# Seeding of the running maximum at the head of each sequence in the WKV scan, with its hand-off between GpSimd, ScalarE and VectorE

A Trainium2 kernel in raw Bass, reviewed for correctness before it was run.

## The reference

~~~python
import numpy as np
import jax
import jax.numpy as jnp
def _softmax(x, axis=-1):
    return jax.nn.softmax(x, axis=axis)
def _gelu(x):
    return jax.nn.gelu(x, approximate=True)
def _silu(x):
    return jax.nn.silu(x)
def _sigmoid(x):
    return jax.nn.sigmoid(x)
def _layernorm(x, axis=-1, eps=1e-05):
    m = jnp.mean(x, axis=axis, keepdims=True)
    v = jnp.var(x, axis=axis, keepdims=True)
    return (x - m) / jnp.sqrt(v + eps)
def _scatter_add(tgt, idx, src, axis=0):
    return tgt.at[idx].add(src)
def _segment_sum(src, seg, n):
    return jax.ops.segment_sum(src, seg, n)
kernel_name = 'mk_audio_tower_d1_tok_audfeat1024_r4_69e794'
def setup_inputs(seed: int=0):
    np.random.seed(seed)
    _w = jnp.asarray
    def _rec_inputs():
        import jax
        import jax.numpy as jnp
        _rk = jax.random.key(seed)
        x = 0.00021031 + 1.00007 * jax.random.normal(jax.random.fold_in(_rk, 1), (32, 750, 256), jnp.float32)
        return x
    x = _rec_inputs()
    def _L0_tok_setup():
        import jax, jax.numpy as jnp
        import numpy as np
        DB4_DEC_LO = np.array([-0.010597401784997278, 0.032883011666982945, 0.030841381835986965, -0.18703481171888114, -0.02798376941698385, 0.6308807679295904, 0.7148465705525415, 0.23037781330885523], dtype=np.float64)
        NUM_LEVELS = 2
        def _afb1d_low(y, h0):
            B, D, N = y.shape
            L = h0.shape[0]
            outsize = (N + L - 1) // 2
            p = 2 * (outsize - 1) - N + L
            yp = jnp.pad(y, ((0, 0), (0, 0), (p // 2, p - p // 2)))
            k = jnp.broadcast_to(h0[None, None, :], (D, 1, L))
            return jax.lax.conv_general_dilated(yp, k, window_strides=(2,), padding='VALID', dimension_numbers=('NCH', 'OIH', 'NCH'), feature_group_count=D)
        key = jax.random.key(seed)
        x = jax.random.normal(key, (8, 1024, 256), dtype=jnp.float32)
        h0 = jnp.asarray(DB4_DEC_LO[::-1].copy(), dtype=jnp.float32)
        return {'x': x, 'h0': h0}
    _L0_tok_all = _L0_tok_setup()
    _L0_tok_in = {k: v for k, v in _L0_tok_all.items() if k in ('h0',)}
    del _L0_tok_all
    def _L0_attn_setup():
        import jax, jax.numpy as jnp
        import numpy as np
        import math
        NEG_INF = -1e+38
        def wkv_scan(w, u, k, v):
            B, T, C = k.shape
            def step(carry, kv_t):
                a, b, pp = carry
                kt, vt = kv_t
                ww = u + kt
                q = jnp.maximum(pp, ww)
                e1 = jnp.exp(pp - q)
                e2 = jnp.exp(ww - q)
                y = (e1 * a + e2 * vt) / (e1 * b + e2)
                ww2 = pp + w
                q2 = jnp.maximum(ww2, kt)
                e1b = jnp.exp(ww2 - q2)
                e2b = jnp.exp(kt - q2)
                return ((e1b * a + e2b * vt, e1b * b + e2b, q2), y)
            init = (jnp.zeros((B, C), k.dtype), jnp.zeros((B, C), k.dtype), jnp.full((B, C), NEG_INF, k.dtype))
            kT = jnp.swapaxes(k, 0, 1)
            vT = jnp.swapaxes(v, 0, 1)
            _, ys = jax.lax.scan(step, init, (kT, vT))
            return jnp.swapaxes(ys, 0, 1)
        key = jax.random.key(seed)
        B, T, C = (16, 256, 256)
        k1, k2, k3, k4 = jax.random.split(key, 4)
        x = jax.random.normal(k1, (B, T, C), dtype=jnp.float32)
        scale = 0.02
        Wk = jax.random.normal(k2, (C, C), dtype=jnp.float32) * scale
        Wr = jax.random.normal(k3, (C, C), dtype=jnp.float32) * scale
        Wo = jax.random.normal(k4, (C, C), dtype=jnp.float32) * scale
        h = np.arange(C, dtype=np.float64)
        decay_speed = -5.0 + 8.0 * (h / (C - 1)) ** (0.7 + 1.3 * 1)
        zigzag = ((np.arange(C) + 1) % 3 - 1) * 0.5
        time_first = np.ones(C) * math.log(0.3) + zigzag
        return {'x': x, 'Wk': Wk, 'Wr': Wr, 'Wo': Wo, 'time_decay': jnp.asarray(decay_speed, dtype=jnp.float32), 'time_first': jnp.asarray(time_first, dtype=jnp.float32)}
    _L0_attn_all = _L0_attn_setup()
    _L0_attn_in = {k: v for k, v in _L0_attn_all.items() if k in ('Wk', 'Wr', 'Wo', 'time_decay', 'time_first')}
    del _L0_attn_all
    def _L0_ffn_setup():
        import jax, jax.numpy as jnp
        import numpy as np
        D_MODEL = 256
        D_FF = 1024
        NUM_EXPERTS = 8
        TOP_K = 2
        BATCH = 4
        SEQ = 512
        key = jax.random.key(seed)
        ks = jax.random.split(key, 8)
        s = 0.02
        x = jax.random.normal(ks[0], (BATCH, SEQ, D_MODEL), dtype=jnp.float32)
        router_w = jax.random.normal(ks[1], (D_MODEL, NUM_EXPERTS), dtype=jnp.float32) * s
        router_b = jnp.zeros((NUM_EXPERTS,), dtype=jnp.float32)
        W1 = jax.random.normal(ks[2], (NUM_EXPERTS, D_MODEL, D_FF), dtype=jnp.float32) * s
        b1 = jnp.zeros((NUM_EXPERTS, D_FF), dtype=jnp.float32)
        W2 = jax.random.normal(ks[3], (NUM_EXPERTS, D_FF, D_MODEL), dtype=jnp.float32) * s
        b2 = jnp.zeros((NUM_EXPERTS, D_MODEL), dtype=jnp.float32)
        return {'x': x, 'router_w': router_w, 'router_b': router_b, 'W1': W1, 'b1': b1, 'W2': W2, 'b2': b2}
    _L0_ffn_all = _L0_ffn_setup()
    _L0_ffn_in = {k: v for k, v in _L0_ffn_all.items() if k in ('router_w', 'router_b', 'W1', 'b1', 'W2', 'b2')}
    del _L0_ffn_all
    return {'x': x, 'L0_tok_h0': _L0_tok_in['h0'], 'L0_attn_Wk': _L0_attn_in['Wk'], 'L0_attn_Wr': _L0_attn_in['Wr'], 'L0_attn_Wo': _L0_attn_in['Wo'], 'L0_attn_time_decay': _L0_attn_in['time_decay'], 'L0_attn_time_first': _L0_attn_in['time_first'], 'L0_ffn_router_w': _L0_ffn_in['router_w'], 'L0_ffn_router_b': _L0_ffn_in['router_b'], 'L0_ffn_W1': _L0_ffn_in['W1'], 'L0_ffn_b1': _L0_ffn_in['b1'], 'L0_ffn_W2': _L0_ffn_in['W2'], 'L0_ffn_b2': _L0_ffn_in['b2']}
def reference(x, L0_tok_h0, L0_attn_Wk, L0_attn_Wr, L0_attn_Wo, L0_attn_time_decay, L0_attn_time_first, L0_ffn_router_w, L0_ffn_router_b, L0_ffn_W1, L0_ffn_b1, L0_ffn_W2, L0_ffn_b2):
    import jax
    import jax.numpy as jnp
    def _L0_tok_ref(x, h0):
        import jax, jax.numpy as jnp
        import numpy as np
        DB4_DEC_LO = np.array([-0.010597401784997278, 0.032883011666982945, 0.030841381835986965, -0.18703481171888114, -0.02798376941698385, 0.6308807679295904, 0.7148465705525415, 0.23037781330885523], dtype=np.float64)
        NUM_LEVELS = 2
        def _afb1d_low(y, h0):
            B, D, N = y.shape
            L = h0.shape[0]
            outsize = (N + L - 1) // 2
            p = 2 * (outsize - 1) - N + L
            yp = jnp.pad(y, ((0, 0), (0, 0), (p // 2, p - p // 2)))
            k = jnp.broadcast_to(h0[None, None, :], (D, 1, L))
            return jax.lax.conv_general_dilated(yp, k, window_strides=(2,), padding='VALID', dimension_numbers=('NCH', 'OIH', 'NCH'), feature_group_count=D)
        y = jnp.swapaxes(x, 1, 2)
        for _ in range(NUM_LEVELS):
            y = _afb1d_low(y, h0)
        return jnp.swapaxes(y, 1, 2)
    def _L0_attn_ref(x, Wk, Wr, Wo, time_decay, time_first):
        import jax, jax.numpy as jnp
        import numpy as np
        import math
        NEG_INF = -1e+38
        def wkv_scan(w, u, k, v):
            B, T, C = k.shape
            def step(carry, kv_t):
                a, b, pp = carry
                kt, vt = kv_t
                ww = u + kt
                q = jnp.maximum(pp, ww)
                e1 = jnp.exp(pp - q)
                e2 = jnp.exp(ww - q)
                y = (e1 * a + e2 * vt) / (e1 * b + e2)
                ww2 = pp + w
                q2 = jnp.maximum(ww2, kt)
                e1b = jnp.exp(ww2 - q2)
                e2b = jnp.exp(kt - q2)
                return ((e1b * a + e2b * vt, e1b * b + e2b, q2), y)
            init = (jnp.zeros((B, C), k.dtype), jnp.zeros((B, C), k.dtype), jnp.full((B, C), NEG_INF, k.dtype))
            kT = jnp.swapaxes(k, 0, 1)
            vT = jnp.swapaxes(v, 0, 1)
            _, ys = jax.lax.scan(step, init, (kT, vT))
            return jnp.swapaxes(ys, 0, 1)
        k = jnp.einsum('btc,hc->bth', x, Wk)
        r = jnp.einsum('btc,hc->bth', x, Wr)
        v = r
        w = -jnp.exp(time_decay)
        y = wkv_scan(w, time_first, k, v)
        out = jax.nn.sigmoid(r) * y
        return jnp.einsum('bth,ch->btc', out, Wo)
    def _L0_ffn_ref(x, router_w, router_b, W1, b1, W2, b2):
        import jax, jax.numpy as jnp
        import numpy as np
        D_MODEL = 256
        D_FF = 1024
        NUM_EXPERTS = 8
        TOP_K = 2
        BATCH = 4
        SEQ = 512
        logits = jnp.einsum('bsd,de->bse', x, router_w) + router_b
        topk_scores, topk_idx = jax.lax.top_k(logits, TOP_K)
        topk_gates = jax.nn.softmax(topk_scores, axis=-1)
        onehot = jax.nn.one_hot(topk_idx, NUM_EXPERTS, dtype=x.dtype)
        combine = jnp.einsum('bsk,bske->bse', topk_gates, onehot)
        combine_e = jnp.moveaxis(combine, -1, 0)
        def expert_step(acc, params):
            w1, bb1, w2, bb2, c = params
            h = jax.nn.relu(jnp.einsum('bsd,df->bsf', x, w1) + bb1)
            y = jnp.einsum('bsf,fd->bsd', h, w2) + bb2
            return (acc + y * c[..., None], None)
        out, _ = jax.lax.scan(expert_step, jnp.zeros_like(x), (W1, b1, W2, b2, combine_e))
        return out
    h = _L0_tok_ref(x, L0_tok_h0)
    h = h + _L0_attn_ref(_layernorm(h, axis=-1), L0_attn_Wk, L0_attn_Wr, L0_attn_Wo, L0_attn_time_decay, L0_attn_time_first)
    h = h + _L0_ffn_ref(_layernorm(h, axis=-1), L0_ffn_router_w, L0_ffn_router_b, L0_ffn_W1, L0_ffn_b1, L0_ffn_W2, L0_ffn_b2)
    return h
_drawn_inputs = setup_inputs
def setup_inputs(seed=0):
    import zlib
    import numpy as np
    out = dict(_drawn_inputs(seed))
    spreads = {'L0_ffn_router_b': (0.0, 0.1), 'L0_ffn_b1': (0.0, 0.1), 'L0_ffn_b2': (0.0, 0.1)}
    factors = {'L0_attn_Wk': 6.377, 'L0_attn_time_first': 61.648}
    for name, (base, spread) in spreads.items():
        noise = np.random.default_rng([zlib.crc32(name.encode()), seed]).standard_normal(out[name].shape)
        drawn = base * np.exp(spread * noise) if base else spread * noise
        out[name] = jnp.asarray(drawn.astype(out[name].dtype))
    for name, factor in factors.items():
        out[name] = (out[name] * factor).astype(out[name].dtype)
    return out
~~~

## The kernel before

This version produced NaN or inf:

~~~text
NonfiniteError: dt.float32@dl_set:[[768, 128], [1, 384]]_acted has 256 nonfinite elements, 0.5208333333333333%
~~~

Parts that the change does not touch are left out, as marked.

~~~python
from contextlib import ExitStack
import concourse.bass as bass
from concourse import mybir
ALU = mybir.AluOpType
ACT = mybir.ActivationFunctionType
F32 = mybir.dt.float32
F32R = mybir.dt.float32r
BF16 = mybir.dt.bfloat16
I32 = mybir.dt.int32
U32 = mybir.dt.uint32
AX = mybir.AxisListType
P = 128
B, T_IN, C = 32, 750, 256
TAPS = 8
T_MID = (T_IN + TAPS - 1) // 2
T = (T_MID + TAPS - 1) // 2
LEFT = TAPS - 2
NTOK = B * T
PAIRS = B // 2
HC = C // P
SEQ = 2 * HC
TP = T + 1
REST = T - P
K_FIRST = (4 * (P - 1) + 4) // P
K_REST = -(-(T_IN - (4 * P - 3 * LEFT)) // P)
STARTS = [P * n for n in range(K_FIRST)] + [T_IN - P * (K_REST - n) for n in range(K_REST)]
NKI = len(STARTS)
assert K_FIRST * P > 4 * (P - 1) + 3 and STARTS[K_FIRST] <= 4 * P - 3 * LEFT
KM, NKM = 126, 3
PAIR_TOK = 2 * T
E, FF = 8, 1024
FC = FF // P
TS = 384
R = TS // P
NT = (2 * NTOK + E * (TS - 1)) // TS
MAXT = NTOK // TS
REG = NTOK + TS
NC = NT + 1
ROW = C + 3
LIST = E * REG + TS
NOGRP = E * REG // R
WROW = 2 * FF + FC * C + FC
W2AT, B1AT = 2 * FF, 2 * FF + FC * C
NEG = -1e38
EPS = 1e-5
EMAX = 2.0 ** 54
CAP = 2.0 ** 55
BAND1, BAND2 = 2 * P + 2 * KM + LEFT, 4 * KM + 2 * T
TAP0 = P + 2 * (KM - 1)
TAPR = LEFT + KM - 1 + 2 * KM
# ... lines 51 to 62 left out
STEPS = 5
class Tables:
    def __init__(self, nc, ctx):
        def sb(name, shape, dt=F32):
            return ctx.enter_context(nc.sbuf_tensor(name, shape, dt))
        self.jcol_i, self.jcol = sb("jcol_i", [P, NC], I32), sb("jcol", [P, NC])
        self.lim_i = sb("lim_i", [P, MAXT], I32)
        self.part_i, self.part = sb("part_i", [P, R + 1], I32), sb("part", [P, R + 1])
        self.ej = sb("ej", [P, NC])
        self.table = sb("table", [P, NC, 3], U32)
        self.ident = sb("ident", [P, P])
def rounds(eng, body, until=PAIRS):
    def pairs(i):
        return [Pair((i - lag) // 2, (i - lag) % 2) if 0 <= i - lag < PAIRS else None for lag in range(STEPS)]
    ahead = STEPS // 2 + 1
    for i in range(2 * ahead):
        body(*pairs(i))
    with eng.Fori(1, until // 2 - ahead + 1) as n:
        for s in range(2):
            body(*(Pair(n + (ahead - 1 - (lag + 1 - s) // 2), (s - lag) % 2) for lag in range(STEPS)))
    for i in range(until, PAIRS + STEPS - 1):
        body(*pairs(i))
def tokens_to_experts(nc, x, taps, taps_down, wkT, wrT, woT, decay, first, rw, rb, out, rows, lists, tables):
    ctx = ExitStack()
    def sb(name, shape, dt=F32):
        return ctx.enter_context(nc.sbuf_tensor(name, shape, dt))
    def ps(name, n=1):
        return ctx.enter_context(nc.psum_tensor(name, [P, 512 * n], F32))
    def sem(name):
        return ctx.enter_context(nc.semaphore(name))
    with ctx:
        wk, wr, wo = sb("wk", [P, HC, C]), sb("wr", [P, HC, C]), sb("wo", [P, HC, C])
        rws, rbs = sb("rws", [P, HC, E]), sb("rbs", [P, E])
        dec, u = sb("dec", [P, HC]), sb("u", [P, HC])
        w, nw = sb("w", [P, HC]), sb("nw", [P, HC])
        wseq = sb("wseq", [P, SEQ, TP])
        diag = sb("diag", [P, P], I32)
        band1, band2 = sb("band1", [P, BAND1]), sb("band2", [P, BAND2])
        ident = tables.ident
        before, ones = sb("before", [P, P], BF16), sb("ones", [P, P], BF16)
        filt = sb("filt", [P, K_FIRST, P])
        filt_rest = sb("filt_rest", [P, K_REST, 2, P])
        eid_i, eid = sb("eid_i", [P, E], I32), sb("eid", [P, E])
        reg_i = sb("reg_i", [P, E], I32)
        ends = sb("region_ends", [P, E])
        tok_i, tok = sb("tok_i", [P, 4], I32), sb("tok", [P, 3])
        c_eps, c_pow, c_neg = sb("c_eps", [P, 3]), sb("c_pow", [P, 3]), sb("c_neg", [P, 3])
        zrow, nobody = sb("zrow", [P, R * C]), sb("nobody", [P, LIST // P], U32)
        xin = sb("xin", [P, 2, 2, NKI, C])
        h = sb("h", [P, 3 * PAIRS, C])
        st1, st2 = sb("st1", [P, 3, 6]), sb("st2", [P, 3, 6])
        mv1, mv2 = sb("mv1", [P, 3, 2]), sb("mv2", [P, 3, 2])
        ve1, rs1, mr1, nb1 = (sb(n, [P, 3]) for n in ("ve1", "rs1", "mr1", "nb1"))
        ve2, rs2, mr2, nb2 = (sb(n, [P, 3]) for n in ("ve2", "rs2", "mr2", "nb2"))
        xn = sb("xn", [P, 3, C])
        xnT = sb("xnT", [P, HC, PAIR_TOK])
        kpad = sb("kpad", [P, 2, SEQ, TP])
        v, er = sb("v", [P, 2, SEQ, T]), sb("er", [P, SEQ * T])
        pp = sb("pp", [P, SEQ, TP])
        dl = sb("dl", [P, SEQ, T])
        dist = sb("dist", [P, 2, SEQ, T])
        es, e2sv = sb("es", [P, 2, SEQ, TP]), sb("e2sv", [P, SEQ, TP])
        e1s, e2s = es[:, 0], es[:, 1]
        ey = sb("ey", [P, SEQ, T])
        sa, sb_ = sb("sa", [P, SEQ, TP]), sb("sbb", [P, SEQ, TP])
        t2, num = sb("t2", [P, SEQ, T]), sb("num", [P, SEQ * T])
        div = sb("div", [P, 2, SEQ * T])
        lnd, inv = sb("lnd", [P, 2, SEQ * T]), sb("inv", [P, 2, SEQ * T])
        oT = sb("oT", [P, HC, 3 * P])
        h1 = sb("h1", [P, 2, 3, C])
        xs = sb("xs", [P, 2, 3, ROW])
        x2T = sb("x2T", [P, HC, 3 * P])
        lg, eq, cand, oh1, lg2, cand2, oh2, place, pl1 = (
            sb(n, [P, 3, E]) for n in ("lg", "eq", "cand", "oh1", "lg2", "cand2", "oh2", "place", "pl1"))
        sel = sb("sel", [P, 3, E], BF16)
        m1, m2, i1, i2, dm, ed, ed1 = (sb(n, [P, 3]) for n in ("m1", "m2", "i1", "i2", "dm", "ed", "ed1"))
        slots, tid = sb("slots", [P, 2, 6], U32), sb("tid", [P, 2, 3], U32)
        jcol_i, jcol, lim_i, part_i, part = tables.jcol_i, tables.jcol, tables.lim_i, tables.part_i, tables.part
        ej, table, e_no = tables.ej, tables.table, eid
        cnt, nts, ends_t, start_t, onesE = (sb(n, [P, E]) for n in ("cnt", "nts", "ends_t", "start_t", "onesE"))
        grp_e = sb("grp_e", [P, E])
        more = sb("more", [P, E, MAXT])
        past, oh, pick = (sb(n, [P, NC, E]) for n in ("past", "oh", "pick"))
        ecl, grp, live, idx_f = (sb(n, [P, NC]) for n in ("ecl", "grp", "live", "idx_f"))
        conv_ps, wo_ps, kr_ps = ps("conv_ps", 2), ps("wo_ps", 2), [ps("kr_ps0"), ps("kr_ps1")]
        tp_ps, cnt_ps = ps("tp_ps"), ps("cnt_ps")
        x2_ps = tp_ps[:, 0:3 * P], wo_ps[:, 512:512 + 3 * P]
        lg_ps = cnt_ps[:, 0:24].rearrange("p (t e) -> p t e", e=E)
        rank_ps, tot_ps = cnt_ps[:, 32:56], cnt_ps[:, 64:72]
        params, loaded, tok_next = sem("params"), sem("loaded"), sem("tok_next")
        stats_seen, slots_seen, sp_seen, act_seen = sem("stats_seen"), sem("slots_seen"), sem("sp_seen"), sem("act_seen")
        tab = sem("tab")
        iotas, consts, bands, filt_done, ready = sem("iotas"), sem("consts"), sem("bands"), sem("filt_done"), sem("ready")
        setup_act, pads = sem("setup_act"), sem("pads")
        x_loaded = [sem("x_loaded0"), sem("x_loaded1")]
        h1_stored = [sem("h1_stored0"), sem("h1_stored1")]
        rows_stored = [sem("rows_stored0"), sem("rows_stored1")]
        listed = [sem("listed0"), sem("listed1")]
        zeroed = sem("zeroed")
        conv_done, h_taken = sem("conv_done"), sem("h_taken")
        ln1, ln2 = sem("ln1"), sem("ln2")
        rstd1, rstd2 = sem("rstd1"), sem("rstd2")
        xn_ready, t1_done, t1_taken = sem("xn_ready"), sem("t1_done"), sem("t1_taken")
        kr_done, kr_taken, er_ready = sem("kr_done"), sem("kr_taken"), sem("er_ready")
        diffs, clamped, exps, state = sem("diffs"), sem("clamped"), sem("exps"), sem("state")
        inv_ready, o_ready, wo_done = sem("inv_ready"), sem("o_ready"), sem("wo_done")
        xn2_ready, t2T_done, t2T_taken = sem("xn2_ready"), sem("t2T_done"), sem("t2T_taken")
        lg_done, route, gate_exp, rank_done = sem("lg_done"), sem("route"), sem("gate_exp"), sem("rank_done")
        N_LN1, N_LN2, N_DIFF, N_EXP, N_STATE, N_OUT, N_ROUTE, N_RSTD = 6, 7, 2, 3, 7, 3, 25, 4
        def tile_of_h(q, t):
            return h[:, bass.ds(q.at(3, t), 1), :].rearrange("p a c -> p (a c)")
        block = ctx.enter_context(nc.Block())
        @block.sync
        def _(sp):
            for dst, src, step in ((band1, taps, 2), (band2, taps_down, 1)):
                sp.dma_start(dst[0:KM, :], bass.AP(src.tensor, src.offset, [[step, KM], [1, dst.shape[1]]])).then_inc(bands, 16)
            sp.dma_start(dec[:, :], decay).then_inc(params, 16)
            sp.dma_start(u[:, :], first).then_inc(params, 16)
            def end_of_waits():
                sp.sem_inc(sp_seen, 1)
            def load(q):
                if not isinstance(q.g, int) or q.g:
                    sp.wait_ge(conv_done, q.at(1, -1))
                    end_of_waits()
                for b in range(2):
                    for lo, n in ((0, K_FIRST), (K_FIRST, K_REST)):
                        src = x[bass.ds(q.at(2, b), 1), STARTS[lo]:STARTS[lo] + n * P, :].rearrange("a (s p) c -> (a p) s c", p=P)
                        sp.dma_start(xin[:, q.s, b, lo:lo + n], src).then_inc(x_loaded[q.s], 16)
            load(Pair(0, 0))
            for dst, src in ((wk, wkT), (wr, wrT), (wo, woT), (rws, rw)):
                sp.dma_start(dst[:, :, :], src.rearrange("(k p) n -> p k n", p=P)).then_inc(loaded, 16)
            sp.dma_start(rbs[:, :], rb.rearrange("(a k) -> a k", a=1).partition_broadcast(P)).then_inc(loaded, 16)
            load(Pair(0, 1))
            sp.wait_ge(pads, 2)
            sp.dma_start(lists.rearrange("(p n) a -> p (n a)", p=P), nobody[:, :]).then_inc(zeroed, 16)
            sp.dma_start(rows[NTOK:NTOK + 1, :], zrow[0:1, 0:ROW]).then_inc(zeroed, 16)
            sp.dma_start(out[NTOK:NTOK + TS, :].rearrange("(p r) c -> p (r c)", p=P),
                         zrow[:, :]).then_inc(zeroed, 16)
            def put(q, dst, src, done):
                seq = dst[bass.ds(q.at(PAIR_TOK), PAIR_TOK), :].rearrange("(b t) c -> b t c", b=2)
                sp.dma_start(seq[:, 0:P, :].rearrange("b t c -> t b c"), src[:, q.s, 0:2, :]).then_inc(done[q.s], 16)
                for b in range(2):
                    sp.dma_start(seq[b, P:T, :], src[b * REST:(b + 1) * REST, q.s, 2, :]).then_inc(done[q.s], 16)
            def body(p0, p1, p2, p3, p4):
                if p3:
                    sp.wait_ge(ln2, p3.at(N_LN2, 1))
                    end_of_waits()
                    put(p3, out, h1, h1_stored)
                if p4:
                    sp.wait_ge(route, p4.at(N_ROUTE, 21))
                    end_of_waits()
                    put(p4, rows, xs, rows_stored)
                if p0 and not (isinstance(p0.g, int) and p0.g == PAIRS // 2 - 1):
                    load(Pair(p0.g + 1, p0.s))
            rounds(sp, body, PAIRS - 2)
            sp.wait_ge(zeroed, 48)
            for s in range(2):
                sp.wait_ge(h1_stored[s], 48 * (PAIRS // 2))
                sp.wait_ge(rows_stored[s], 48 * (PAIRS // 2))
                sp.wait_ge(listed[s], 96 * (PAIRS // 2))
        @block.gpsimd
        def _(pool):
            pool.iota(diag[:, :], [[1, P]], base=0, channel_multiplier=-1).then_inc(iotas, 1)
            pool.iota(eid_i[:, :], [[1, E]], base=0, channel_multiplier=0).then_inc(iotas, 1)
            pool.iota(reg_i[:, :], [[REG, E]], base=0, channel_multiplier=0).then_inc(iotas, 1)
            pool.iota(tok_i[:, 0:2], [[T, 2]], base=0, channel_multiplier=1).then_inc(iotas, 1)
            pool.iota(tok_i[:, 2:4], [[P - REST, 2]], base=P, channel_multiplier=1).then_inc(iotas, 1)
            pool.iota(jcol_i[:, :], [[1, NC]], base=0, channel_multiplier=0).then_inc(iotas, 1)
            pool.iota(lim_i[:, :], [[TS, MAXT]], base=0, channel_multiplier=0).then_inc(iotas, 1)
            pool.iota(part_i[:, 0:R], [[1, R]], base=0, channel_multiplier=R).then_inc(iotas, 1)
            pool.iota(part_i[:, R:R + 1], [[0, 1]], base=0, channel_multiplier=1).then_inc(iotas, 1)
            pool.memset(zrow[:, :], 0.0).then_inc(pads, 1)
            pool.memset(nobody[:, :], NTOK).then_inc(pads, 1)
            pool.memset(c_eps[:, :], EPS).then_inc(pads, 1)
            pool.memset(c_pow[:, :], -0.5).then_inc(pads, 1)
            pool.memset(c_neg[:, :], -1.0).then_inc(pads, 1)
            pool.memset(kpad[:, :, :, 0:1], NEG).then_inc(pads, 1)
            pool.memset(es[:, :, :, 0:1], 0.0).then_inc(pads, 1)
            pool.memset(e2sv[:, :, 0:1], 0.0).then_inc(pads, 1)
            pool.wait_ge(pads, 8)
            def rstd(q, stats, n, mv, ve, rs, mr, nb, done):
                pool.wait_ge(stats, q.at(n, n))
                pool.wait_ge(done, q.at(N_RSTD))
                pool.tensor_tensor(ve[:, :], mv[:, :, 1], c_eps[:, :], ALU.add).then_inc(done, 1)
                pool.wait_ge(done, q.at(N_RSTD, 1))
                pool.tensor_tensor(rs[:, :], ve[:, :], c_pow[:, :], ALU.pow).then_inc(done, 1)
                pool.wait_ge(done, q.at(N_RSTD, 2))
                pool.tensor_tensor(mr[:, :], mv[:, :, 0], rs[:, :], ALU.mult).then_inc(done, 1)
                pool.wait_ge(done, q.at(N_RSTD, 3))
                pool.tensor_tensor(nb[:, :], mr[:, :], c_neg[:, :], ALU.mult).then_inc(done, 1)
            def body(p0, p1, p2, p3, p4):
                if p3:
                    rstd(p3, ln2, N_LN2, mv2, ve2, rs2, mr2, nb2, rstd2)
                if p0:
                    pool.wait_ge(xn_ready, p0.at(3))
                    rstd(p0, ln1, N_LN1, mv1, ve1, rs1, mr1, nb1, rstd1)
                if p4:
                    pool.wait_ge(route, p4.at(N_ROUTE, 24))
                    pool.sem_inc(slots_seen, 1)
                    for c in range(6):
                        pool.indirect_dma_start(lists, bass.IndirectOffsetOnAxis(slots[:, p4.s, c:c + 1], 0),
                                                tid[:, p4.s, c % 3:c % 3 + 1], None).then_inc(listed[p4.s], 16)
            pool.wait_ge(zeroed, 48)
            rounds(pool, body)
        @block.scalar
        def _(act):
            act.preload_act_table_set("natural_log_exp_and_others")
            act.wait_ge(params, 32)
            act.activation(nw[:, :], dec[:, :], ACT.Exp).then_inc(setup_act, 1)
            act.wait_ge(consts, 11)
            def body(p0, p1, p2, p3, p4):
                if p2:
                    act.wait_ge(state, p2.at(N_STATE))
                    act.wait_ge(diffs, p2.at(N_DIFF, 2))
                    for n, (sign, bias) in enumerate(((1.0, nw), (-1.0, w))):
                        for k in range(HC):
                            a = slice(2 * k, 2 * k + 2)
                            act.activation(dist[:, n, a, :], dl[:, a, :], ACT.Relu, bias=bias[:, k:k + 1], scale=sign).then_inc(clamped, 1)
                    act.wait_ge(clamped, p2.at(4, 4))
                    act.activation(es[:, :, :, 1:TP], dist[:, :, :, :], ACT.Exp, scale=-1.0).then_inc(exps, 1)
                if p1:
                    act.wait_ge(kr_done, p1.at(4))
                    for k in range(HC):
                        act.wait_ge(t1_done, p1.at(HC, k + 1))
                        act.activation(xnT[:, k, :], kr_ps[k][:, 0:PAIR_TOK], ACT.Copy).then_inc(t1_taken, 1)
                if p2:
                    for k in range(HC):
                        a = slice(2 * k, 2 * k + 2)
                        act.activation(ey[:, a, :], dl[:, a, :], ACT.Exp, bias=u[:, k:k + 1]).then_inc(exps, 1)
                    act.wait_ge(kr_taken, p2.at(4, 4))
                    act.activation(er[:, :], v[:, p2.s].rearrange("p a t -> p (a t)"), ACT.Exp, scale=-1.0).then_inc(er_ready, 1)
                if p0:
                    act.wait_ge(conv_done, p0.at(1, 1))
                    act.sem_inc(act_seen, 1)
                    act.activation(h[:, bass.ds(p0.at(3), 3), :], conv_ps[:, 0:3 * C].rearrange("p (t c) -> p t c", c=C),
                                   ACT.Copy).then_inc(h_taken, 1)
                if p4:
                    act.wait_ge(route, p4.at(N_ROUTE, 14))
                    act.activation(ed[:, :], dm[:, :], ACT.Exp).then_inc(gate_exp, 1)
                def kr(j):
                    k = j % 2
                    dst = (kpad[:, p1.s, 2 * k:2 * k + 2, 1:TP], v[:, p1.s, 2 * k:2 * k + 2, :])[j // 2]
                    act.wait_ge(kr_done, p1.at(4, j + 1))
                    act.activation(dst, kr_ps[k][:, 0:PAIR_TOK].rearrange("p (b t) -> p b t", b=2), ACT.Copy).then_inc(kr_taken, 1)
                if p1:
                    kr(0)
                    kr(1)
                if p3:
                    act.wait_ge(rstd2, p3.at(N_RSTD, N_RSTD))
                    act.wait_ge(rows_stored[p3.s], p3.slot_at(48))
                    for t in range(3):
                        act.activation(xs[:, p3.s, t, 0:C], h1[:, p3.s, t, :], ACT.Identity,
                                       bias=nb2[:, t:t + 1], scale=rs2[:, t:t + 1]).then_inc(xn2_ready, 1)
                for k in range(HC):
                    if p3:
                        act.wait_ge(lg_done, p3.at(1))
                        act.wait_ge(t2T_done, p3.at(HC, k + 1))
                        act.activation(x2T[:, k, :], x2_ps[k], ACT.Copy).then_inc(t2T_taken, 1)
                    if p0 and k == 1:
                        act.wait_ge(rstd1, p0.at(N_RSTD, N_RSTD))
                        act.wait_ge(t1_done, p0.at(HC))
                        act.sem_inc(act_seen, 1)
                        for t in range(3):
                            act.activation(xn[:, t, :], tile_of_h(p0, t), ACT.Identity,
                                           bias=nb1[:, t:t + 1], scale=rs1[:, t:t + 1]).then_inc(xn_ready, 1)
                    if p1:
                        kr(2 + k)
                if p2:
                    act.wait_ge(state, p2.at(N_STATE, 7))
                    act.activation(lnd[:, :, :], div[:, :, :], ACT.Ln).then_inc(inv_ready, 1)
                    act.wait_ge(inv_ready, p2.at(2, 1))
                    act.wait_ge(o_ready, p2.at(N_OUT))
                    act.activation(inv[:, :, :], lnd[:, :, :], ACT.Exp, scale=-1.0).then_inc(inv_ready, 1)
            rounds(act, body)
        @block.tensor
        def _(pe):
            pe.wait_ge(bands, 32)
            mats = []
            for s, start in enumerate(STARTS):
                o, n = (0, P) if s < K_FIRST else (P, REST)
# ... lines 343 to 375 left out
                pe.wait_ge(ln2, q.at(N_LN2))
                for t in range(3):
                    for k in range(HC):
                        last = pe.matmul(wo_ps[:, t * C:(t + 1) * C], oT[:, k, t * P:(t + 1) * P], wo[:, k, :], start=k == 0, stop=k == HC - 1)
                last.then_inc(wo_done, 1)
            def kr(q, j):
                pe.wait_ge(kr_taken, q.at(4, max(0, j - 1)))
                m = j % 2
                for k in range(HC):
                    last = pe.matmul(kr_ps[m][:, 0:PAIR_TOK], (wk, wr)[j // 2][:, k, m * P:(m + 1) * P], xnT[:, k, :],
                                     start=k == 0, stop=k == HC - 1)
                last.then_inc(kr_done, 1)
            def body(p0, p1, p2, p3, p4):
                if p0:
                    conv_first(p0)
                if p1:
                    pe.wait_ge(xn_ready, p1.at(3, 3))
                    pe.wait_ge(kr_taken, p1.at(4))
                    for k in range(HC):
                        transposes(xn, kr_ps[k], t1_done, k, True)
                if p3:
                    project(p3)
                if p0:
                    conv_rest(p0)
                if p1:
                    if p1.first():
                        pe.wait_ge(loaded, 16 * 5)
                    pe.wait_ge(t1_taken, p1.at(HC, HC))
                    kr(p1, 0)
                if p4:
                    ranks(p4)
                if p1:
                    kr(p1, 1)
                    kr(p1, 2)
                if p3:
                    pe.wait_ge(xn2_ready, p3.at(3, 3))
                    pe.wait_ge(ln2, p3.at(N_LN2, 1))
                    pe.wait_ge(t2T_taken, p3.at(HC))
                    for k in range(HC):
                        transposes(xs[:, p3.s], x2_ps[k], t2T_done, k, False)
                if p1:
                    kr(p1, 3)
                if p3:
                    pe.wait_ge(t2T_taken, p3.at(HC, HC))
                    pe.wait_ge(route, p3.at(N_ROUTE))
                    for t in range(3):
                        for k in range(HC):
                            last = pe.matmul(cnt_ps[:, t * E:(t + 1) * E], x2T[:, k, t * P:(t + 1) * P], rws[:, k, :],
                                             start=k == 0, stop=k == HC - 1)
                    last.then_inc(lg_done, 1)
            def ranks(q):
                pe.wait_ge(route, q.at(N_ROUTE, 13))
                flat = sel[:, :, :].rearrange("p t e -> p (t e)")
                pe.matmul(rank_ps[:, 2 * E:3 * E], ones[:, :], flat[:, 0:E], start=True, stop=False, skip_group_check=True)
                pe.matmul(rank_ps[:, E:3 * E], ones[:, :], flat[:, 0:2 * E], start=False, stop=False, skip_group_check=True)
                pe.matmul(rank_ps, before[:, :], flat, start=False, stop=True, skip_group_check=True)
                for t in range(3):
                    last = pe.matmul(tot_ps, ones[:, :], sel[:, t, :], start=t == 0, stop=t == 2)
                last.then_inc(rank_done, 1)
            rounds(pe, body)
        @block.vector
        def _(dve):
            dve.wait_ge(iotas, 5)
            dve.tensor_scalar(ident[:, :], diag[:, :], 0.0, None, ALU.is_equal).then_inc(consts, 1)
            dve.tensor_scalar(before[:, :], diag[:, :], 0.0, None, ALU.is_gt).then_inc(consts, 1)
            dve.memset(ones[:, :], 1.0).then_inc(consts, 1)
            dve.memset(wseq[:, :, :], 0.0).then_inc(consts, 1)
            dve.memset(filt_rest[:, :, :, :], 0.0).then_inc(consts, 1)
            dve.tensor_copy(eid[:, :], eid_i[:, :]).then_inc(consts, 1)
            dve.tensor_copy(ends[:, :], reg_i[:, :]).then_inc(consts, 1)
            dve.tensor_copy(tok[:, 0:2], tok_i[:, 0:2]).then_inc(consts, 1)
            dve.tensor_copy(tok[0:REST, 2:3], tok_i[0:REST, 2:3]).then_inc(consts, 1)
            dve.wait_ge(consts, 9)
            dve.tensor_scalar(tok[REST:P, 2:3], tok_i[REST:P, 2:3], float(T - REST), None, ALU.add).then_inc(consts, 1)
            dve.wait_ge(params, 32)
            dve.wait_ge(setup_act, 1)
            dve.tensor_scalar(w[:, :], nw[:, :], -1.0, None, ALU.mult).then_inc(consts, 1)
            dve.wait_ge(filt_done, 1)
            dve.tensor_copy(filt[:, :, :], conv_ps[:, 0:K_FIRST * P].rearrange("p (s t) -> p s t", t=P)).then_inc(ready, 1)
            rest = conv_ps[:, 512:512 + K_REST * REST].rearrange("p (s t) -> p s t", t=REST)
            for b in range(2):
                dve.tensor_copy(filt_rest[:, :, b, b * REST:(b + 1) * REST], rest).then_inc(ready, 1)
            dve.wait_ge(consts, 11)
            for k in range(HC):
                dve.tensor_scalar(wseq[:, 2 * k:2 * k + 2, :], wseq[:, 2 * k:2 * k + 2, :], w[:, k:k + 1], None, ALU.add).then_inc(consts, 1)
            dve.wait_ge(consts, 13)
            dve.memset(wseq[:, :, 0:1], -3e38).then_inc(consts, 1)
            dve.wait_ge(consts, 14)
            dve.wait_ge(pads, 8)
            dve.wait_ge(loaded, 16 * 5)
            def aggregate(q, st, mv, n, at, done):
                dve.wait_ge(done, q.at(n, at))
                dve.sem_inc(stats_seen, 1)
                for t in range(3):
                    dve.bn_aggr(mv[:, t, :], st[:, t, :]).then_inc(done, 1)
            def flat(a):
                return a[:, :, :].rearrange("p a t -> p (a t)")
            def body(p0, p1, p2, p3, p4):
                def route_to(k):
                    if p4:
                        while routed[0] < k:
                            router[routed[0]](p4)
                            routed[0] += 1
                routed = [0]
                if p2:
                    dve.wait_ge(kr_taken, p2.at(4, 2))
                    dve.wait_ge(diffs, p2.at(N_DIFF))
                    dve.tensor_tensor_scan(flat(pp), flat(wseq), kpad[:, p2.s].rearrange("p a t -> p (a t)"), NEG,
                                           ALU.add, ALU.max).then_inc(diffs, 1)
                route_to(1)
                if p2:
                    dve.wait_ge(clamped, p2.at(4))
                    dve.wait_ge(exps, p2.at(N_EXP))
                    dve.wait_ge(diffs, p2.at(N_DIFF, 1))
                    dve.tensor_tensor(dl[:, :, :], kpad[:, p2.s, :, 1:TP], pp[:, :, 0:T], ALU.subtract).then_inc(diffs, 1)
                route_to(2)
                if p3:
                    dve.wait_ge(inv_ready, p3.at(2, 2))
                    dve.wait_ge(wo_done, p3.at(1))
                    dve.tensor_tensor(num[:, :], num[:, :], inv[:, 0, :], ALU.mult).then_inc(o_ready, 1)
                    route_to(4)
                    dve.wait_ge(o_ready, p3.at(N_OUT, 1))
                    for n, (a, o) in enumerate(((slice(0, P), oT[:, :, 0:2 * P]), (slice(P, T), oT[:, :, 2 * P:3 * P]))):
                        dve.tensor_tensor(o.rearrange("p k (b t) -> p k b t", b=2), *(
                            i.rearrange("p (k b t) -> p k b t", k=HC, b=2)[:, :, :, a] for i in (num[:, :], inv[:, 1, :])),
                            ALU.mult).then_inc(o_ready, 1)
                        route_to(5 + n)
                route_to(7)
                if p0:
                    dve.wait_ge(h_taken, p0.at(1, 1))
                    dve.wait_ge(ln1, p0.at(N_LN1))
                    dve.sem_inc(stats_seen, 1)
                    for t in range(3):
                        dve.bn_stats(st1[:, t, :], tile_of_h(p0, t)).then_inc(ln1, 1)
                        route_to(8 + t)
                    dve.wait_ge(rstd1, p0.at(N_RSTD))
                    aggregate(p0, st1, mv1, N_LN1, 3, ln1)
                route_to(11)
                if p2:
                    dve.wait_ge(exps, p2.at(N_EXP, 1))
                    dve.wait_ge(kr_taken, p2.at(4, 4))
                    dve.wait_ge(state, p2.at(N_STATE))
                    dve.tensor_tensor(e2sv[:, :, 1:TP], e2s[:, :, 1:TP], v[:, p2.s], ALU.mult).then_inc(state, 1)
                    route_to(12)
                    dve.tensor_tensor_scan(flat(sb_), e1s.rearrange("p a t -> p (a t)"), e2s.rearrange("p a t -> p (a t)"), 0.0,
                                           ALU.mult, ALU.add).then_inc(state, 1)
                    route_to(13)
                    dve.wait_ge(state, p2.at(N_STATE, 1))
                    dve.tensor_tensor_scan(flat(sa), e1s.rearrange("p a t -> p (a t)"), flat(e2sv), 0.0, ALU.mult, ALU.add).then_inc(state, 1)
                route_to(14)
                if p3:
                    dve.wait_ge(wo_done, p3.at(1, 1))
                    dve.wait_ge(h1_stored[p3.s], p3.slot_at(48))
                    dve.wait_ge(xn2_ready, p3.at(3))
                    dve.tensor_tensor(h1[:, p3.s], wo_ps[:, 0:3 * C].rearrange("p (t c) -> p t c", c=C),
                                      h[:, bass.ds(p3.at(3), 3), :], ALU.add).then_inc(ln2, 1)
                    route_to(15)
                    dve.wait_ge(ln2, p3.at(N_LN2, 1))
                    dve.wait_ge(rstd2, p3.at(N_RSTD))
                    for t in range(3):
                        dve.bn_stats(st2[:, t, :], h1[:, p3.s, t, :]).then_inc(ln2, 1)
                        route_to(16 + t)
                    aggregate(p3, st2, mv2, N_LN2, 4, ln2)
                route_to(18)
                if p2:
                    dve.wait_ge(exps, p2.at(N_EXP, 3))
                    dve.scalar_tensor_tensor(out=t2[:, :, :], in0=ey[:, :, :], scalar=CAP, in1=v[:, p2.s],
                                             op0=ALU.min, op1=ALU.mult).then_inc(state, 1)
                    route_to(20)
                    dve.wait_ge(inv_ready, p2.at(2))
                    dve.wait_ge(state, p2.at(N_STATE, 2))
                    dve.scalar_tensor_tensor(out=div[:, 0, :].rearrange("p (a t) -> p a t", t=T), in0=ey[:, :, :], scalar=CAP,
                                             in1=sb_[:, :, 0:T], op0=ALU.min, op1=ALU.add).then_inc(state, 1)
                    route_to(22)
                    dve.wait_ge(state, p2.at(N_STATE, 4))
                    dve.wait_ge(o_ready, p2.at(N_OUT))
                    dve.tensor_tensor(num[:, :].rearrange("p (a t) -> p a t", t=T), t2[:, :, :], sa[:, :, 0:T], ALU.add).then_inc(state, 1)
                    route_to(23)
                    dve.wait_ge(er_ready, p2.at(1, 1))
                    dve.tensor_scalar(div[:, 1, :], er[:, :], EMAX, 1.0, ALU.min, ALU.add).then_inc(state, 1)
                route_to(N_ROUTE)
            def over_e(a):
                return a.unsqueeze(2).to_broadcast([P, 3, E])
            def over_t(a):
                return a.unsqueeze(1).to_broadcast([P, 3, E])
            def route_step(ins):
                ins.then_inc(route, 1)
            def after(q, k):
                dve.wait_ge(route, q.at(N_ROUTE, k))
            def logits(q):
                dve.wait_ge(lg_done, q.at(1, 1))
                after(q, 0)
                route_step(dve.tensor_tensor(lg[:, :, :], lg_ps, over_t(rbs[:, :]), ALU.add))
            def best(q):
                after(q, 1)
# ... lines 571 to 696 left out
def experts(nc, ew, b2, out, rows, lists, tables):
    ctx = ExitStack()
    def sb(name, shape, dt=F32):
        return ctx.enter_context(nc.sbuf_tensor(name, shape, dt))
    def ps(name):
        return ctx.enter_context(nc.psum_tensor(name, [P, 512], F32))
    def sem(name):
        return ctx.enter_context(nc.semaphore(name))
    with ctx:
# ... lines 706 to 719 left out
        xt = [ps("xt0"), ps("xt1")]
        idx_ready, waits_over = sem("idx_ready"), sem("waits_over")
        w_in, tid_in, x_in, b2_in, y_sent = ([sem(f"{n}{s}") for s in range(2)] for n in ("w_in", "tid_in", "x_in", "b2_in", "y_sent"))
        xt_done, xhi_done, xlo_done = sem("xt_done"), sem("xhi_done"), sem("xlo_done")
        whi_done, wlo_done, b1_done = sem("whi_done"), sem("wlo_done"), sem("b1_done")
        hp_done, hid_done, hhi_done, hlo_done = sem("hp_done"), sem("hid_done"), sem("hhi_done"), sem("hlo_done")
        acc_done, y_taken, y_ready, marks = sem("acc_done"), sem("y_taken"), sem("y_ready"), sem("marks")
        N_MARK = 6
        PIECE = B1AT // FC
# ... lines 729 to 962 left out
def audio_tower(nc, x, taps, taps_down, wkT, wrT, woT, decay, first, rw, rb, ew, b2, out):
    rows = nc.dram_tensor("token_rows", (NTOK + 1, ROW), F32, kind="Internal").ap()
    lists = nc.dram_tensor("expert_lists", (LIST, 1), U32, kind="Internal").ap()
# ... lines 966 to 969 left out
def kernel(x, L0_tok_h0, L0_attn_Wk, L0_attn_Wr, L0_attn_Wo, L0_attn_time_decay, L0_attn_time_first,
# ... lines 971 to 990 left out
    for name, a in ins.items():
        arrays[f"in_{name}"] = np.ascontiguousarray(a)
        args[name] = nc.dram_tensor(f"in_{name}", a.shape, mybir.dt.from_np(a.dtype), kind="ExternalInput").ap()
    out = nc.dram_tensor("out_rows", (NTOK + TS, C), F32, kind="ExternalOutput").ap()
# ... lines 995 to 998 left out
~~~

## The change

The WKV recurrence runs as a flattened scan in which column 0 of each sequence resets the running maximum. That column used to hold `NEG`, so the first token's distance came out near 1e38 and the `ey` exponential overflowed. The new version copies each sequence's first key into column 0 on GpSimd, so the first distance is zero and the exponential stays finite. A new semaphore, `seeded`, hands the column to the VectorE scan.

~~~diff
--- before.py
+++ after.py
@@ -153,8 +153,9 @@
         stats_seen, slots_seen, sp_seen, act_seen = sem("stats_seen"), sem("slots_seen"), sem("sp_seen"), sem("act_seen")
         tab = sem("tab")
         iotas, consts, bands, filt_done, ready = sem("iotas"), sem("consts"), sem("bands"), sem("filt_done"), sem("ready")
         setup_act, pads = sem("setup_act"), sem("pads")
+        seeded = sem("seeded")
         x_loaded = [sem("x_loaded0"), sem("x_loaded1")]
         h1_stored = [sem("h1_stored0"), sem("h1_stored1")]
         rows_stored = [sem("rows_stored0"), sem("rows_stored1")]
         listed = [sem("listed0"), sem("listed1")]
@@ -235,12 +236,11 @@
             pool.memset(nobody[:, :], NTOK).then_inc(pads, 1)
             pool.memset(c_eps[:, :], EPS).then_inc(pads, 1)
             pool.memset(c_pow[:, :], -0.5).then_inc(pads, 1)
             pool.memset(c_neg[:, :], -1.0).then_inc(pads, 1)
-            pool.memset(kpad[:, :, :, 0:1], NEG).then_inc(pads, 1)
             pool.memset(es[:, :, :, 0:1], 0.0).then_inc(pads, 1)
             pool.memset(e2sv[:, :, 0:1], 0.0).then_inc(pads, 1)
-            pool.wait_ge(pads, 8)
+            pool.wait_ge(pads, 7)
             def rstd(q, stats, n, mv, ve, rs, mr, nb, done):
                 pool.wait_ge(stats, q.at(n, n))
                 pool.wait_ge(done, q.at(N_RSTD))
                 pool.tensor_tensor(ve[:, :], mv[:, :, 1], c_eps[:, :], ALU.add).then_inc(done, 1)
@@ -250,8 +250,11 @@
                 pool.tensor_tensor(mr[:, :], mv[:, :, 0], rs[:, :], ALU.mult).then_inc(done, 1)
                 pool.wait_ge(done, q.at(N_RSTD, 3))
                 pool.tensor_tensor(nb[:, :], mr[:, :], c_neg[:, :], ALU.mult).then_inc(done, 1)
             def body(p0, p1, p2, p3, p4):
+                if p2:
+                    pool.wait_ge(kr_taken, p2.at(4, 2))
+                    pool.tensor_copy(kpad[:, p2.s, :, 0:1], kpad[:, p2.s, :, 1:2]).then_inc(seeded, 1)
                 if p3:
                     rstd(p3, ln2, N_LN2, mv2, ve2, rs2, mr2, nb2, rstd2)
                 if p0:
                     pool.wait_ge(xn_ready, p0.at(3))
@@ -460,9 +463,9 @@
                 dve.tensor_scalar(wseq[:, 2 * k:2 * k + 2, :], wseq[:, 2 * k:2 * k + 2, :], w[:, k:k + 1], None, ALU.add).then_inc(consts, 1)
             dve.wait_ge(consts, 13)
             dve.memset(wseq[:, :, 0:1], -3e38).then_inc(consts, 1)
             dve.wait_ge(consts, 14)
-            dve.wait_ge(pads, 8)
+            dve.wait_ge(pads, 7)
             dve.wait_ge(loaded, 16 * 5)
             def aggregate(q, st, mv, n, at, done):
                 dve.wait_ge(done, q.at(n, at))
                 dve.sem_inc(stats_seen, 1)
@@ -478,8 +481,9 @@
                             routed[0] += 1
                 routed = [0]
                 if p2:
                     dve.wait_ge(kr_taken, p2.at(4, 2))
+                    dve.wait_ge(seeded, p2.at(1, 1))
                     dve.wait_ge(diffs, p2.at(N_DIFF))
                     dve.tensor_tensor_scan(flat(pp), flat(wseq), kpad[:, p2.s].rearrange("p a t -> p (a t)"), NEG,
                                            ALU.add, ALU.max).then_inc(diffs, 1)
                 route_to(1)
~~~

## The check

The check is the build for the chip, then a run in the instruction-level simulator with its race detector on. The run must end, and the outputs must be finite and agree with the reference within bounds. The ways it can end:

A. it passes
B. a data race: two accesses to the same memory (SBUF, PSUM or DRAM) that nothing orders, a PSUM bank conflict among them
C. a semaphore race: a wait that different increments can meet, or an increment or clear that is not ordered with a wait and can change what the wait sees
D. deadlock or hang: instructions wait on each other for ever, whether the build finds the cycle, the simulator stops, or the run times out
E. NaN or inf turns up in an output or on the way
F. wrong values: finite, but they differ from the reference by more than the check allows
G. a read of memory that was never written or still holds another tile's data, or an access out of bounds
H. the build refuses the kernel: no space, an operand or instruction that the hardware rules do not allow, or a check of the builder such as low-precision accumulation
I. the chip stops the program with an error

## The review, before the run

**Buffer `kpad`, read after write.** ScalarE writes columns 1:TP in `kr(0)` and `kr(1)`. GpSimd waits `kr_taken, p2.at(4, 2)`, so both halves of this pair have landed before it reads column 1. VectorE waits `seeded, p2.at(1, 1)` before the scan reads column 0. Both hand-offs are ordered.

**Buffer `kpad`, reuse of a slot.** Pair q's copy overwrites column 0, which pair q-2's scan read. `kr_taken` at 4q+2 follows ScalarE's `kr(1)` for pair q. Earlier in that round ScalarE waited `state, p2.at(N_STATE)` and `diffs, p2.at(N_DIFF, 2)` with p2 = q-1, which puts VectorE past pair q-2.

In the other direction, ScalarE overwrites column 1 for pair q+2 only after `state` shows pair q finished on VectorE. VectorE passed `seeded` before that work. The chain is closed.

**Counts.** `pads` now has seven increments: `zrow`, `nobody`, `c_eps`, `c_pow`, `c_neg`, `es`, `e2sv`. Both visible full waits were lowered to 7, and sync's `pads, 2` still covers the first two memsets. `seeded` rises once per pair and is waited at q+1. `rounds` gives both engines the same p2 pairs.

**Deadlock.** GpSimd's copy opens round i and needs `kr_taken` from ScalarE's round i-1. GpSimd's own round i-1 needs `ln2`, `ln1` and `route` values that VectorE issues in that same round. None of these waits is on VectorE's round i, so there is no cycle.

**Uninitialised data and shapes.** Column 0 lost its memset, but every scan of a slot follows its copy. The copy is `[P, 4, 1]` in SBUF with matching dtypes, which GpSimd may access.

**Scan reset.** `wseq` column 0 is -3e38, so the maximum at column 0 is the seeded key k0. Then `pp[0] = k0` and `dl` at token 0 is 0. The state is right: `e2s` is exp(-relu(w)) = 1 and `e1s` multiplies a zero state, so a = v and b = 1 after token 0. From then on one of e1, e2 is always 1, so b stays at least 1.

**Numerics of the first output: the place that deserves the least trust.** The output is (sa + ey·v)/(sb_ + ey). At token 0, `sa[:, :, 0]` and `sb_[:, :, 0]` are 0, because column 0 of `es` and `e2sv` is 0. The denominator is therefore `ey` alone.

The old distance of 1e38 made `ey` infinite, and `ALU.min` with `CAP` turned it into 2^55, giving y = v. Now `ey = exp(0 + u)`.

The check multiplies `time_first` by 61.648. The base values are ln 0.3 plus 0, 0.5 or -0.5, which gives u of about -74.2, -43.4 and -105.05.
- exp(-43.4) is about 1.4e-19, which divides out.
- exp(-74.2) is about 6e-33, still a normal number.
- exp(-105.05) is about 2.4e-46, below half the smallest fp32 subnormal (about 7e-46), so it rounds to 0.

One channel in three (85 of 256) therefore has `div[:, 0]` = 0 + 0 at token 0 of every sequence. `act.activation(lnd[:, :, :], div[:, :, :], ACT.Ln)` takes ln(0) = -inf. Exp with scale -1 then gives inf, and `num` = 0 times inf gives NaN.

The reference is safe because it subtracts q = max(pp, u + k), so e2 is exactly 1. No visible line puts a floor under `ey` or `div`; `CAP` bounds only the top. The earlier error shows that the simulator inspects activation outputs, so the `lnd` result of pair 0 should be caught there.

Two escapes remain. Host code not shown could alter `first`. A simulator whose Ln(0) is finite would give y = 0 in place of v, which is wrong values.

**Other sources of overflow.** For later tokens `dl` is bounded by k minus the previous k, around ten, while u is at most -43. So `ey` cannot overflow.

Chances: A 4%, B 3%, C 1%, D 2%, E 84%, F 4%, G 1%, H 1%, I 0%.

Forecast: E

## The result

The version produced NaN or inf.

~~~text
NonfiniteError: dt.float32@div_set:[[1536, 128], [1, 1536]]_acted has 170 nonfinite elements, 0.08646647135416666%
~~~

## The repair

A later version passed the same check. Against the failing version:

~~~diff
--- before.py
+++ after.py
@@ -39,18 +39,19 @@
 ROW = C + 3
 LIST = E * REG + TS
 NOGRP = E * REG // R
 WROW = 2 * FF + FC * C + FC
 W2AT, B1AT = 2 * FF, 2 * FF + FC * C
 NEG = -1e38
 EPS = 1e-5
 EMAX = 2.0 ** 54
 CAP = 2.0 ** 55
+SEED = 2.0 ** -26
 BAND1, BAND2 = 2 * P + 2 * KM + LEFT, 4 * KM + 2 * T
 TAP0 = P + 2 * (KM - 1)
 TAPR = LEFT + KM - 1 + 2 * KM
 ROW1, ROW2 = BAND1 + 2 * (KM - 1), BAND2 + KM - 1
 class Pair:
     def __init__(self, g, s):
         self.g, self.s = g, s
     def at(self, per_pair, more=0):
         return self.g * (2 * per_pair) + (per_pair * self.s + more)
@@ -101,18 +102,19 @@
         ident = tables.ident
         before, ones = sb("before", [P, P], BF16), sb("ones", [P, P], BF16)
         filt = sb("filt", [P, K_FIRST, P])
         filt_rest = sb("filt_rest", [P, K_REST, 2, P])
         eid_i, eid = sb("eid_i", [P, E], I32), sb("eid", [P, E])
         reg_i = sb("reg_i", [P, E], I32)
         ends = sb("region_ends", [P, E])
         tok_i, tok = sb("tok_i", [P, 4], I32), sb("tok", [P, 3])
         c_eps, c_pow, c_neg = sb("c_eps", [P, 3]), sb("c_pow", [P, 3]), sb("c_neg", [P, 3])
+        c_seed, c_zero = sb("c_seed", [P, SEQ, 1]), sb("c_zero", [P, SEQ, 1])
         zrow, nobody = sb("zrow", [P, R * C]), sb("nobody", [P, LIST // P], U32)
         xin = sb("xin", [P, 2, 2, NKI, C])
         h = sb("h", [P, 3 * PAIRS, C])
         st1, st2 = sb("st1", [P, 3, 6]), sb("st2", [P, 3, 6])
         mv1, mv2 = sb("mv1", [P, 3, 2]), sb("mv2", [P, 3, 2])
         ve1, rs1, mr1, nb1 = (sb(n, [P, 3]) for n in ("ve1", "rs1", "mr1", "nb1"))
         ve2, rs2, mr2, nb2 = (sb(n, [P, 3]) for n in ("ve2", "rs2", "mr2", "nb2"))
         xn = sb("xn", [P, 3, C])
         xnT = sb("xnT", [P, HC, PAIR_TOK])
@@ -231,35 +233,40 @@
             pool.iota(jcol_i[:, :], [[1, NC]], base=0, channel_multiplier=0).then_inc(iotas, 1)
             pool.iota(lim_i[:, :], [[TS, MAXT]], base=0, channel_multiplier=0).then_inc(iotas, 1)
             pool.iota(part_i[:, 0:R], [[1, R]], base=0, channel_multiplier=R).then_inc(iotas, 1)
             pool.iota(part_i[:, R:R + 1], [[0, 1]], base=0, channel_multiplier=1).then_inc(iotas, 1)
             pool.memset(zrow[:, :], 0.0).then_inc(pads, 1)
             pool.memset(nobody[:, :], NTOK).then_inc(pads, 1)
             pool.memset(c_eps[:, :], EPS).then_inc(pads, 1)
             pool.memset(c_pow[:, :], -0.5).then_inc(pads, 1)
             pool.memset(c_neg[:, :], -1.0).then_inc(pads, 1)
-            pool.memset(es[:, :, :, 0:1], 0.0).then_inc(pads, 1)
-            pool.memset(e2sv[:, :, 0:1], 0.0).then_inc(pads, 1)
-            pool.wait_ge(pads, 7)
+            pool.memset(es[:, 0, :, 0:1], 0.0).then_inc(pads, 1)
+            pool.memset(es[:, 1, :, 0:1], SEED).then_inc(pads, 1)
+            pool.memset(c_seed[:, :, :], SEED).then_inc(pads, 1)
+            pool.memset(c_zero[:, :, :], 0.0).then_inc(pads, 1)
+            pool.wait_ge(pads, 9)
             def rstd(q, stats, n, mv, ve, rs, mr, nb, done):
                 pool.wait_ge(stats, q.at(n, n))
                 pool.wait_ge(done, q.at(N_RSTD))
                 pool.tensor_tensor(ve[:, :], mv[:, :, 1], c_eps[:, :], ALU.add).then_inc(done, 1)
                 pool.wait_ge(done, q.at(N_RSTD, 1))
                 pool.tensor_tensor(rs[:, :], ve[:, :], c_pow[:, :], ALU.pow).then_inc(done, 1)
                 pool.wait_ge(done, q.at(N_RSTD, 2))
                 pool.tensor_tensor(mr[:, :], mv[:, :, 0], rs[:, :], ALU.mult).then_inc(done, 1)
                 pool.wait_ge(done, q.at(N_RSTD, 3))
                 pool.tensor_tensor(nb[:, :], mr[:, :], c_neg[:, :], ALU.mult).then_inc(done, 1)
             def body(p0, p1, p2, p3, p4):
                 if p2:
                     pool.wait_ge(kr_taken, p2.at(4, 2))
-                    pool.tensor_copy(kpad[:, p2.s, :, 0:1], kpad[:, p2.s, :, 1:2]).then_inc(seeded, 1)
+                    pool.tensor_tensor(kpad[:, p2.s, :, 0:1], kpad[:, p2.s, :, 1:2], c_zero[:, :, :], ALU.add).then_inc(seeded, 1)
+                    pool.wait_ge(kr_taken, p2.at(4, 4))
+                    pool.wait_ge(state, p2.at(N_STATE))
+                    pool.tensor_tensor(e2sv[:, :, 0:1], v[:, p2.s, :, 0:1], c_seed[:, :, :], ALU.mult).then_inc(seeded, 1)
                 if p3:
                     rstd(p3, ln2, N_LN2, mv2, ve2, rs2, mr2, nb2, rstd2)
                 if p0:
                     pool.wait_ge(xn_ready, p0.at(3))
                     rstd(p0, ln1, N_LN1, mv1, ve1, rs1, mr1, nb1, rstd1)
                 if p4:
                     pool.wait_ge(route, p4.at(N_ROUTE, 24))
                     pool.sem_inc(slots_seen, 1)
                     for c in range(6):
@@ -458,37 +465,37 @@
             rest = conv_ps[:, 512:512 + K_REST * REST].rearrange("p (s t) -> p s t", t=REST)
             for b in range(2):
                 dve.tensor_copy(filt_rest[:, :, b, b * REST:(b + 1) * REST], rest).then_inc(ready, 1)
             dve.wait_ge(consts, 11)
             for k in range(HC):
                 dve.tensor_scalar(wseq[:, 2 * k:2 * k + 2, :], wseq[:, 2 * k:2 * k + 2, :], w[:, k:k + 1], None, ALU.add).then_inc(consts, 1)
             dve.wait_ge(consts, 13)
             dve.memset(wseq[:, :, 0:1], -3e38).then_inc(consts, 1)
             dve.wait_ge(consts, 14)
-            dve.wait_ge(pads, 7)
+            dve.wait_ge(pads, 9)
             dve.wait_ge(loaded, 16 * 5)
             def aggregate(q, st, mv, n, at, done):
                 dve.wait_ge(done, q.at(n, at))
                 dve.sem_inc(stats_seen, 1)
                 for t in range(3):
                     dve.bn_aggr(mv[:, t, :], st[:, t, :]).then_inc(done, 1)
             def flat(a):
                 return a[:, :, :].rearrange("p a t -> p (a t)")
             def body(p0, p1, p2, p3, p4):
                 def route_to(k):
                     if p4:
                         while routed[0] < k:
                             router[routed[0]](p4)
                             routed[0] += 1
                 routed = [0]
                 if p2:
                     dve.wait_ge(kr_taken, p2.at(4, 2))
-                    dve.wait_ge(seeded, p2.at(1, 1))
+                    dve.wait_ge(seeded, p2.at(2, 1))
                     dve.wait_ge(diffs, p2.at(N_DIFF))
                     dve.tensor_tensor_scan(flat(pp), flat(wseq), kpad[:, p2.s].rearrange("p a t -> p (a t)"), NEG,
                                            ALU.add, ALU.max).then_inc(diffs, 1)
                 route_to(1)
                 if p2:
                     dve.wait_ge(clamped, p2.at(4))
                     dve.wait_ge(exps, p2.at(N_EXP))
                     dve.wait_ge(diffs, p2.at(N_DIFF, 1))
                     dve.tensor_tensor(dl[:, :, :], kpad[:, p2.s, :, 1:TP], pp[:, :, 0:T], ALU.subtract).then_inc(diffs, 1)
@@ -519,18 +526,19 @@
                     dve.wait_ge(exps, p2.at(N_EXP, 1))
                     dve.wait_ge(kr_taken, p2.at(4, 4))
                     dve.wait_ge(state, p2.at(N_STATE))
                     dve.tensor_tensor(e2sv[:, :, 1:TP], e2s[:, :, 1:TP], v[:, p2.s], ALU.mult).then_inc(state, 1)
                     route_to(12)
                     dve.tensor_tensor_scan(flat(sb_), e1s.rearrange("p a t -> p (a t)"), e2s.rearrange("p a t -> p (a t)"), 0.0,
                                            ALU.mult, ALU.add).then_inc(state, 1)
                     route_to(13)
                     dve.wait_ge(state, p2.at(N_STATE, 1))
+                    dve.wait_ge(seeded, p2.at(2, 2))
                     dve.tensor_tensor_scan(flat(sa), e1s.rearrange("p a t -> p (a t)"), flat(e2sv), 0.0, ALU.mult, ALU.add).then_inc(state, 1)
                 route_to(14)
                 if p3:
                     dve.wait_ge(wo_done, p3.at(1, 1))
                     dve.wait_ge(h1_stored[p3.s], p3.slot_at(48))
                     dve.wait_ge(xn2_ready, p3.at(3))
                     dve.tensor_tensor(h1[:, p3.s], wo_ps[:, 0:3 * C].rearrange("p (t c) -> p t c", c=C),
                                       h[:, bass.ds(p3.at(3), 3), :], ALU.add).then_inc(ln2, 1)
                     route_to(15)
~~~

## Which parts matter

Each of these was run through the same check:

- the repair without its part at lines 467 to 467 (from `dve.wait_ge(pads, 7)`) of the failing version: passed the check
- only the part of the repair at lines 467 to 467 (from `dve.wait_ge(pads, 7)`) of the failing version: deadlocked ("DeadlockException: Deadlock detected! / simulate(): machine quiescent with 5 timeline(s) still parked — deadlock: /   core 0 I-1372: parked on SemWait { wait: SyncWait { sync_type: semaphore, id: 131, ant_name: Some("xn_ready"), wait_mode: sem_ge_imm, wait_value: Some(3), wait_reg: None }, receive_overhead_ns: 12 }")
- the repair without its part at lines 240 to 242 (from `pool.memset(es[:, :, :, 0:1], 0.0).then_inc(pads, 1)`) of the failing version: deadlocked ("DeadlockException: Deadlock detected! / simulate(): machine quiescent with 5 timeline(s) still parked — deadlock: /   core 0 I-1400: parked on SemWait { wait: SyncWait { sync_type: semaphore, id: 131, ant_name: Some("xn_ready"), wait_mode: sem_ge_imm, wait_value: Some(3), wait_reg: None }, receive_overhead_ns: 12 }")
- the repair without its part at lines 256 to 256 (from `pool.tensor_copy(kpad[:, p2.s, :, 0:1], kpad[:, p2.s, :, 1:2]).then_in`) of the failing version: read memory that it had not written, or went out of bounds ("RuntimeError: Attempt to read data for sbuf tensor e2sv (id: 67) accessed memory that's partially uninitialized")
- the repair without its part at lines 485 to 528 (from `dve.wait_ge(seeded, p2.at(1, 1))`) of the failing version: failed with a data race ("RaceCondition: Single-core race (core 0) / READ(e2sv) without proper synchronization with prior op WRITE(e2sv) which is Pool instruction #33, but this READ is only synchronized with Pool instructions through #32. / Prior Instruction I-397 :  PL TensorTensor wait:S[state]>=0 out=[dt.float32@e2sv_set:[[772, 128], [193, 4]]] in=[dt.float32@v_set:[[1536, 128], [192, 4]], dt.float32@c_seed_set:[[4, 128], [1, 4]]] op=AluOpType.mult  update:S[seeded]++1")
- only the part of the repair at lines 48 to 48 (from `BAND1, BAND2 = 2 * P + 2 * KM + LEFT, 4 * KM + 2 * T`) of the failing version: produced NaN or inf, as before

## Why

**The fault.** The output of the scan is (sa + ey·v) / (sb_ + ey). At the first token, `sa[:, :, 0:T]` and `sb_[:, :, 0:T]` supply column 0 of the two state scans. In the failing version that column is exactly 0, because of `pool.memset(es[:, :, :, 0:1], 0.0)` and `pool.memset(e2sv[:, :, 0:1], 0.0)`. The denominator there is `ey` alone.

Before the change, `NEG` in `kpad` made the first distance about 1e38, so `ey` was infinite. By the code, `min` with `CAP` would have turned it into 2^55, so the quotient would still have been v. The check stopped that version because the Exp result itself was infinite: 256 elements are 128 partitions times two sequences.

The change copies k0 into column 0, so the first distance is 0 and `ey` = exp(u). The check scales `time_first` by 61.648. One class of channels has u = 61.648·(ln 0.3 − 0.5) ≈ −105.05, and exp of that is about 2.4e-46. Half the smallest fp32 subnormal is about 7e-46, so `ey` is 0 and `div[:, 0, :]` is 0 at that token.

`act.activation(lnd[:, :, :], div[:, :, :], ACT.Ln)` then takes the logarithm of 0. The message fits this instruction: its operand has 2·768 = 1536 elements per partition. That channel class has 85 members and a pair holds two sequences, which gives the 170 elements. `div[:, 1, :]` is at least 1 and adds none. The other two classes, with `ey` near 6e-33 and 1.4e-19, stayed finite.

The reference has no such case. It subtracts q = max(pp, ww), so e2 is 1 at the first token.

**The cure.** The repair starts the state with a small weight on the first value. `es[:, 1, :, 0:1]` becomes `SEED` = 2^-26, and GpSimd writes v0·`SEED` into column 0 of `e2sv` for each pair. At token 0 the quotient is (SEED·v0 + ey·v0)/(SEED + ey) = v0 for any `ey`, and the denominator is at least 2^-26.

At the next column the seed is added to 1 and to v0 at a relative size of at most 2^-26. That is below half an fp32 step, so it rounds away if the scan rounds to fp32. This removes the division by zero itself and does not merely silence the check.

**What the runs decide about the parts.**
- The `SEED` constant alone: same failure as before.
- Without the GpSimd hunk: `e2sv` is read partly uninitialised, since its memset is gone and nothing else fills column 0.
- Without the hunk on VectorE's `seeded` waits, which leaves the old `seeded, p2.at(1, 1)` in place: a race on `e2sv`. The read is ordered only through Pool instruction #32, and the write is #33. `dve.wait_ge(seeded, p2.at(2, 2))` supplies that edge.
- Without the memset hunk: `pads` reaches 7 while VectorE waits for 9 in its preamble, before its first `bn_stats`. GpSimd then lacks `ln1`, ScalarE lacks `rstd1`, and `xn_ready` never reaches 3. Line 467 alone deadlocks for the same reason.
- Without the change at line 467, so that VectorE still waits for 7: passed. Raising that count to 9 is not needed. VectorE's wait on `seeded` already comes after GpSimd's `pool.wait_ge(pads, 9)`.

**Not settled.** No run separates the `tensor_tensor` add with `c_zero` from the former `tensor_copy`. By the arithmetic it is still a copy, and nothing shows that it matters. The message does not name the pair; every pair has the same zeros.

## On a chip

It would very likely do harm on a chip too. By the code, with `ey` at 0, the first token's numerator is 0 in those channels, so a result from Ln(0) that leaves the following Exp finite would give 0 in place of v0, while −inf would go through Exp to +inf (the Trainium skill's "ScalarE: Activation LUTs" gives +Inf for +Inf) and then to 0·inf on VectorE. What Ln returns for 0 on the chip, and how its Exp treats −105, is not shown.

## The review in hindsight

The forecast of E was right, and for the right reason. Two steps decided it. The first was "The denominator is therefore `ey` alone", taken from the zero column 0 of `es` and `e2sv`. The second was putting the check's own factor into u and finding exp(-105.05) below half the smallest subnormal.

The review also named the instruction that stopped the run, the Ln over `div`. Its 85 channels times two sequences give the 170 elements of the message exactly. It stated what the old sentinel had done ("`ALU.min` with `CAP` turned it into 2^55, giving y = v") and so saw what was lost with it.

The ordering and count checks agree with the runs: the failing version met no race or deadlock before the nonfinite value. One escape was put too widely: a finite Ln(0) gives y = 0 only if the Exp after it also stays finite. The forecast did not rest on it.

## What to carry to other kernels

When a sentinel is replaced because it overflows, work out what else depended on the extreme value. Here, in one class of channels, the clipped infinity was the only thing that kept the first denominator away from zero. A scan whose output drops the reference's max-subtraction needs its smallest denominator computed with the scaled inputs of the check, at the first step above all. When a column moves from a one-time memset to a write per pair, check that each write is ordered after the previous pair's reads and before this pair's reads; the race on `e2sv` showed the second of these missing.
